# A change to a kernel

A Trainium2 kernel in Tile for eight cores. Each change is traced through the code before it is run; then its result is given, and at the end why.

## The inputs

From the reference program:

~~~python
kernel_name = 'mk_conv_seq_d4_conv_nchw16_8d143f'
~~~

The reference program's inputs, by name, type and shape, before any split over the cores:

~~~text
x: bfloat16 [8, 16, 512, 512]
L0_conv_w1: bfloat16 [16, 16, 3, 3]
L0_conv_b1: bfloat16 [16]
L0_conv_w2: bfloat16 [16, 16, 3, 3]
L0_conv_b2: bfloat16 [16]
L1_conv_w1: bfloat16 [16, 16, 3, 3]
L1_conv_b1: bfloat16 [16]
L1_conv_w2: bfloat16 [16, 16, 3, 3]
L1_conv_b2: bfloat16 [16]
L3_conv_w1: bfloat16 [16, 16, 3, 3]
L3_conv_b1: bfloat16 [16]
L3_conv_w2: bfloat16 [16, 16, 3, 3]
L3_conv_b2: bfloat16 [16]
~~~

## The kernel

This version passes the check below.

~~~python
import numpy as np
import ml_dtypes
import concourse.bass as bass
import concourse.tile as tile
from concourse import mybir
from concourse.libnrt import (
    PhysicalAddress,
    get_dma_mask_from_physical,
    logical_to_physical_core_id,
)
BF = mybir.dt.bfloat16
F32 = mybir.dt.float32
I32 = mybir.dt.int32
ALU = mybir.AluOpType
ACTF = mybir.ActivationFunctionType
AX = mybir.AxisListType
CONVS = ["L0_conv_w1", "L0_conv_w2", "L1_conv_w1", "L1_conv_w2", "L3_conv_w1", "L3_conv_w2"]
BIASES = ["L0_conv_b1", "L0_conv_b2", "L1_conv_b1", "L1_conv_b2", "L3_conv_b1", "L3_conv_b2"]
MAGIC = float(1.5 * 2**23)
def input_shard_spec():
    return {}
def const_tables():
    p = np.arange(128)
    m = np.arange(128)
    cb = np.zeros((128, 648), np.float32)
    cb[:, 0:128] = np.eye(128)
    cb[:, 128:256] = -np.eye(128)
    cb[:96, 256:384] = (p[:96, None] % 16 == m[None, :] % 16)
    cb[:96, 384:390] = (p[:96, None] // 16 == np.arange(6)[None, :])
    cb[:, 392:520] = (p[:, None] // 16 == m[None, :] // 16) & (p[:, None] % 16 == 0)
    cb[:, 520:648] = (p[:, None] // 16 == m[None, :] // 16) & (p[:, None] % 16 == 1)
    cf = np.zeros((128, 128 + 64 + 2), np.float32)
    cf[:, 0:128] = np.eye(128)
    sc = np.arange(64)
    cf[:, 128:192] = (p[:, None] % 16 == sc[None, :] % 16) & (p[:, None] // 32 == sc[None, :] // 16)
    cf[:, 192] = ((p >> 4) & 1) == 0
    cf[:, 193] = ((p >> 4) & 1) == 1
    em = np.ones((8, 128, 12), np.float32)
    q = p >> 5
    r = (p >> 4) & 1
    for c in range(8):
        mt = float(c != 0)
        mb = float(c != 7)
        hm1 = np.where(r == 0, mt, 1.0)
        h31 = np.where(r == 0, 1.0, mb)
        em[c, :, 0] = np.where(q == 0, mt, 1.0)
        em[c, :, 1] = np.where(q == 0, hm1, 1.0)
        em[c, :, 2] = np.where(q == 3, h31, 1.0)
        em[c, :, 3] = np.where(q == 3, mb, 1.0)
        em[c, :, 4] = np.where(q == 2, h31, 1.0)
        em[c, :, 5] = hm1
        em[c, :, 6] = h31
        em[c, :, 7] = mt
        em[c, :, 8] = mb
        em[c, :, 9] = np.where(q == 0, mt, 1.0)
        em[c, :, 10] = np.where(q == 3, mb, 1.0)
        em[c, :, 11] = np.where(q == 0, mt, np.where(q == 3, mb, 1.0))
    return cb.astype(ml_dtypes.bfloat16), cf, em
TA, TB, TC, TD, TE, HM1, H31, MTOP, MBOT, NTOP, NBOT, NTB = range(12)
IDX = {0: 0, 3: 1, 1: 2, 2: 3}
FILL = 20
class Ctx:
    pass
def load_weights(K, ins):
    nc, V, T = K.nc, K.nc.vector, K.nc.tensor
    with K.tc.sbuf_pool(name="pw", bufs=1) as PW:
        w_all = PW.tile([96, 144], BF, name="w_all")
        b_all = PW.tile([96, 1], BF, name="b_all")
        for i in range(6):
            nc.scalar.dma_start(out=w_all[16 * i:16 * i + 16, :], in_=ins[CONVS[i]][:, :, :, :].rearrange("o i a b -> o (i a b)"))
        for i in range(6):
            nc.gpsimd.dma_start(out=b_all[16 * i:16 * i + 16, :], in_=ins[BIASES[i]][:].unsqueeze(1))
        cb, cf = K.cb, K.cf
        wv = w_all[:].rearrange("p (ci t) -> p ci t", t=9)
        wrep = PW.tile([96, 9, 8, 16], BF, name="wrep")
        for rep in range(8):
            V.tensor_copy(wrep[:, :, rep, :], wv.rearrange("p ci t -> p t ci"))
        wt = K.PS.tile([128, 2, 512], F32, name="ps")
        TT = PW.tile([128, 3, 6, 3, 16], F32, name="TT")
        for tap in range(9):
            T.matmul(wt[:, tap // 5, (tap % 5) * 96:(tap % 5) * 96 + 96],
                     lhsT=wrep[:, tap].rearrange("p r c -> p (r c)"), rhs=cb[0:96, 0:96], start=True, stop=True)
        for tap in range(9):
            V.tensor_copy(TT[:, tap // 3, :, tap % 3, :], wt[:, tap // 5, (tap % 5) * 96:(tap % 5) * 96 + 96].rearrange("p (c o) -> p c o", o=16))
        def m(ap):
            return ap.rearrange("p c k o -> p (c k) o")
        W32 = K.W32
        Tk = [m(TT[:, ky]) for ky in range(3)]
        m0, m1 = cf[:, 192:193], cf[:, 193:194]
        tmp = PW.tile([128, 18, 16], F32, name="tmp")
        V.tensor_scalar(tmp[:], Tk[0], m0, None, op0=ALU.mult)
        V.scalar_tensor_tensor(m(W32[:, 0, :, :, 0:16]), Tk[1], m1, tmp[:], op0=ALU.mult, op1=ALU.add)
        V.tensor_scalar(m(W32[:, 0, :, :, 16:32]), Tk[0], m1, None, op0=ALU.mult)
        V.tensor_scalar(m(W32[:, 1, :, :, 0:16]), Tk[2], m0, None, op0=ALU.mult)
        tmp2 = PW.tile([128, 18, 16], F32, name="tmp2")
        V.tensor_scalar(tmp2[:], Tk[1], m0, None, op0=ALU.mult)
        V.scalar_tensor_tensor(m(W32[:, 1, :, :, 16:32]), Tk[2], m1, tmp2[:], op0=ALU.mult, op1=ALU.add)
        bd = PW.tile([96, 6], BF, name="bd")
        V.tensor_scalar(bd[:], cb[0:96, 384:390], b_all[:], None, op0=ALU.mult)
        bt = K.PS.tile([128, 2, 512], F32, name="ps")
        T.matmul(bt[:, 0, 0:6], lhsT=cb[0:96, 256:384], rhs=bd[:], start=True, stop=True)
        V.tensor_copy(K.bv[:], bt[:, 0, 0:6])
def masked_biases(K):
    for l in range(3):
        K.nc.vector.tensor_scalar(K.bm[:, l, :], K.em[:, 0:9], K.bv[:, 2 * l:2 * l + 1], None, op0=ALU.mult)
def conv_mm(K, wl, rows, cols, src, bank):
    for ab in range(2):
        for dx in range(3):
            for t in rows:
                for q in cols:
                    a = src(t, q, ab, dx)
                    if a is None:
                        continue
                    K.nc.tensor.matmul(bank(t)[32 * q:32 * q + 32, :], lhsT=K.W32[32 * t:32 * t + 32, ab, wl, dx, :], rhs=a,
                                       start=(ab == 0 and dx == 0), stop=(ab == 1 and dx == 2), tile_position=(32 * t, 32 * q))
def evac_h(K, l, H, ps2, masks, np_, rows):
    A = K.nc.scalar
    def ev(i0, n, ps, k0, mk):
        o, i = H[0:np_, i0:i0 + n, 1:513], ps[0:np_, k0:k0 + n, :]
        if mk is None:
            A.activation(o, i, ACTF.Relu, bias=K.bv[0:np_, 2 * l:2 * l + 1])
        else:
            A.activation(o, i, ACTF.Relu, bias=K.bm[0:np_, l, mk:mk + 1], scale=K.em[0:np_, mk:mk + 1])
    m0, m3 = masks
    if m0 is None and m3 is None and 3 in rows:
        ev(0, 2, ps2[0], 0, None)
    else:
        ev(0, 1, ps2[0], 0, m0)
        if 3 in rows:
            ev(1, 1, ps2[0], 1, m3)
    if 1 in rows:
        K.alt += 1
        if K.alt % 2 or K.light:
            ev(2, 2, ps2[1], 0, None)
        else:
            K.nc.vector.tensor_scalar(H[0:np_, 2:4, 1:513], ps2[1][0:np_], K.bv[0:np_, 2 * l:2 * l + 1], 0.0, op0=ALU.add, op1=ALU.max)
def evac_res(K, l, pst, n, a, dst, resid, add):
    b2 = K.bv[:, 2 * l + 1:2 * l + 2]
    if a == 0 and not K.light:
        K.nc.vector.scalar_tensor_tensor(dst, pst[0][:, 0:n, :], b2, resid, op0=ALU.add, op1=ALU.add)
    else:
        t = K.RT.tile([128, 2, 512], BF, name="rt")
        K.nc.scalar.activation(t[:, 0:n], pst[a][:, 0:n, :], ACTF.Identity, bias=b2)
        (K.nc.gpsimd if K.light else K.nc.vector).tensor_tensor(dst, t[:, 0:n], resid, op=ALU.add)
def hbank(ps2):
    return lambda s: ps2[IDX[s] // 2][:, IDX[s] % 2, :]
def mm_h(K, wl, rows, cols, src):
    n = 2 if 1 in rows else 1
    ps2 = [K.PS.tile([128, 2, 512], F32, name="ps") for _ in range(n)]
    conv_mm(K, wl, rows, cols, src, hbank(ps2))
    return ps2
B0 = {0: (-3, 3, 4, 3), 1: (-2, 3, 4, 3), 2: (-1, 2, 3, 2)}
B0M = {
    0: {0: (TA, None), 1: (TA, TC), 2: (TB, TD), 3: (None, TD)},
    1: {0: (TA, TC), 1: (TB, TD), 2: (None, None), 3: (None, TE)},
    2: {0: (TB, None), 1: (None, None), 2: (None, TC)},
}
def b0_load(K, idx):
    N0 = K.N0
    for s in range(4):
        lo, hi = (0 if s == 0 else -3), (8 if s == 3 else 11)
        for r in range(2):
            d = N0[32 * s + 16 * r:32 * s + 16 * r + 16]
            K.ldq().dma_start(out=d[:, lo + 3:hi + 3, 1:513], in_=K.xg[r, :, bass.ds(32 * idx + 8 * s + lo, hi - lo), 0, :])
            if s == 0:
                K.ldq().dma_start(out=d[:, 0:3, 1:513], in_=K.xg[r, :, bass.ds((32 * idx + 253) % 256, 3), 0, :])
            if s == 3:
                K.ldq().dma_start(out=d[:, 11:14, 1:513], in_=K.xg[r, :, bass.ds((32 * idx + 32) % 256, 3), 0, :])
def mul(K, ap, col):
    K.nc.vector.tensor_scalar(ap, ap, K.em[0:ap.shape[0], col:col + 1], None, op0=ALU.mult)
def b0_layer(K, l, woff, resid, dst):
    base, step, nv, nu = B0[l]
    Hs = K.H0
    w0 = woff
    def c1(v):
        def src(s, j, ab, dx):
            p = base + step * j + v + ab
            if l == 1 and j == 3 and v >= 2:
                return None
            o = K.n0base(p) + w0 + dx
            return K.N0f[32 * s:32 * s + 32, o:o + 512]
        ps2 = mm_h(K, 2 * l, range(4), range(4), src)
        evac_h(K, l, Hs[v], ps2, B0M[l][v], 96 if (l == 1 and v >= 2) else 128, range(4))
    def c2(u):
        nj = 3 if (l == 1 and u >= 1) else 4
        pst = [K.PS.tile([128, 2, 512], F32, name="ps") for _ in range(2)]
        conv_mm(K, 2 * l + 1, range(nj), range(4),
                lambda j, s, ab, dx: Hs[u + ab][32 * j:32 * j + 32, IDX[s], dx:dx + 512],
                lambda j: pst[j // 2][:, j % 2, :])
        for a in range(2):
            n = min(2, nj - 2 * a)
            evac_res(K, l, pst, n, a, dst(2 * a, n, u), resid(2 * a, n, u), K.nc.vector)
    for v in range(nv):
        c1(v)
        yield "c1"
    for u in range(nu):
        c2(u)
        yield "c2"
def b0_pre(K):
    N0 = K.N0
    mul(K, N0[:, 0:3, 1:513], NTOP)
    mul(K, N0[:, 11:14, 1:513], NBOT)
    def view(l):
        base, step, nv, nu = B0[l]
        def f(j0, n, u):
            i = base + 1 + 3 + u + step * j0
            return N0[:, i:i + step * (n - 1) + 1:step, 1:513]
        return f
    yield from b0_layer(K, 0, 0, view(0), view(0))
    mul(K, N0[:, 1:3, 1:513], NTOP)
    mul(K, N0[:, 11:13, 1:513], NBOT)
    yield from b0_layer(K, 1, 0, view(1), view(1))
def xc_psum(K, m, h):
    ps = K.PL.tile([128, 2, 512], F32, name=K.pln)
    for i in range(2):
        n = K.N0[:, 3 + 4 * m + 2 * h + i]
        K.nc.tensor.matmul(ps[:, i, :], lhsT=K.cb[:, 0:128], rhs=n[:, 1:513], start=True, stop=False)
        K.nc.tensor.matmul(ps[:, i, :], lhsT=K.cb[:, 128:256], rhs=n[:, 0:512], start=False, stop=True)
    return ps
def gmax_to_all(K, col, out):
    V, T = K.nc.vector, K.nc.tensor
    mt = K.PL.tile([128, 2, 512], F32, name=K.pln)
    T.matmul(mt[0:1, 0, 0:128], lhsT=col, rhs=K.cf[:, 0:128], start=True, stop=True)
    g1 = K.P0.tile([1, 1], F32, name=f"g1_{K.uid()}")
    V.tensor_reduce(g1[:], mt[0:1, 0, 0:128], axis=AX.X, op=ALU.max)
    if out is not None:
        bcast(K, g1, out)
    return g1
def bcast(K, g1, out):
    mb = K.PL.tile([128, 2, 512], F32, name=K.pln)
    K.nc.tensor.matmul(mb[:, 0, 0:1], lhsT=K.ones[:], rhs=g1[:], start=True, stop=True)
    K.nc.vector.tensor_copy(out, mb[:, 0, 0:1])
def lsb_consts(K, g, q5):
    V = K.nc.vector
    V.tensor_scalar(q5[:, 0:1], g, float(np.sqrt(2.0)), None, op0=ALU.mult)
    V.tensor_scalar(q5[:, 1:2].bitcast(I32), q5[:, 0:1].bitcast(I32), 0x7F800000, None, op0=ALU.bitwise_and)
    V.tensor_scalar(q5[:, 2:3], q5[:, 1:2], 2.0**-6, None, op0=ALU.mult)
    V.reciprocal(q5[:, 3:4], q5[:, 2:3])
    V.tensor_scalar(q5[:, 3:4], q5[:, 3:4], 1.2, None, op0=ALU.mult)
    V.tensor_scalar(q5[:, 3:4].bitcast(I32), q5[:, 3:4].bitcast(I32), 0x7F800000, None, op0=ALU.bitwise_and)
    V.tensor_scalar(q5[:, 4:5], q5[:, 3:4], q5[:, 3:4], 10.0, op0=ALU.mult, op1=ALU.mult)
    V.tensor_tensor(q5[:, 5:6], q5[:, 2:3], q5[:, 2:3], op=ALU.mult)
def l2(K, L2, q5, gm, known=None):
    nc = K.nc
    V, A, G, T = nc.vector, nc.scalar, nc.gpsimd, nc.tensor
    lsb, inv, thr, l2q = q5[:, 2:3], q5[:, 3:4], q5[:, 4:5], q5[:, 5:6]
    MM = range(2)
    t1, t2, k, k1b, k2b, U = L2.t1, L2.t2, L2.k, L2.k1b, L2.k2b, L2.U
    def fl(a):
        return a.rearrange("p u w -> p (u w)")
    def v8(a):
        return a.rearrange("p u (b w) -> p u b w", w=8)
    def red(eng, o, a):
        eng.tensor_reduce(o, a.rearrange("p u (b w) -> p b u w", w=8), axis=AX.XY, op=ALU.add)
    for m in MM:
        for h in range(2):
            xc = xc_psum(K, m, h)
            A.activation(t1[m][:, 2 * h:2 * h + 2], xc[:], ACTF.Copy)
    if known is None:
        V.tensor_reduce(gm[:, 0:1], fl(t1[0][:]), axis=AX.X, op=ALU.max, apply_absolute_value=True)
        gmax_to_all(K, gm[:, 0:1], L2.gall[:])
        lsb_consts(K, L2.gall[:], q5)
    else:
        lsb_consts(K, known, q5)
    for m in MM:
        V.tensor_scalar(t2[m][:], t1[m][:], inv, MAGIC, op0=ALU.mult, op1=ALU.add)
        V.tensor_scalar(k[:, m], t2[m][:], MAGIC, None, op0=ALU.subtract)
        for ch, kb in ((1, k2b), (0, k1b)):
            for h in range(2):
                pk = K.PL.tile([128, 2, 512], F32, name=K.pln)
                for i in range(2):
                    T.matmul(pk[:, i, :], lhsT=K.cb[:, 392 + 128 * ch:520 + 128 * ch], rhs=k[:, m, 2 * h + i, :], start=True, stop=True)
                A.activation(kb[:, m, 2 * h:2 * h + 2, :], pk[:], ACTF.Copy)
    if known is None:
        V.tensor_reduce(gm[:, 1:2], fl(t1[1][:]), axis=AX.X, op=ALU.max, apply_absolute_value=True)
    for m in MM:
        G.tensor_tensor(t2[m][:], k[:, m], k2b[:, m], op=ALU.mult)
    red(V, U[:, 0, 0], k[:, 0])
    red(V, U[:, 0, 1], k[:, 1])
    for m in MM:
        V.tensor_tensor(t1[m][:], k[:, m], k1b[:, m], op=ALU.mult)
        red(V, U[:, 1, m], t1[m][:])
    for m in MM:
        red(V, U[:, 2, m], t2[m][:])
    sp = K.PL.tile([128, 2, 512], F32, name=K.pln)
    for u in range(3):
        T.matmul(sp[:, 0, 64 * u:64 * u + 64], lhsT=U[:, u].rearrange("p m b -> p (m b)"), rhs=K.cf[:, 128:192], start=True, stop=True)
    Sg = L2.Sg
    V.tensor_copy(Sg[:].rearrange("p u s c -> p (u s c)"), sp[:, 0, 0:192])
    S0, S1, S2 = Sg[:, 0], Sg[:, 1], Sg[:, 2]
    A1, A2, A11, A12, A22 = S0[:, :, 0], S0[:, :, 1], S1[:, :, 0], S2[:, :, 0], S2[:, :, 1]
    cnt = [0]
    def new():
        cnt[0] += 1
        return L2.sc[:, cnt[0] - 1, :]
    def tt(a, b, op, o=None):
        o = new() if o is None else o
        V.tensor_tensor(o, a, b, op=op)
        return o
    def cen(a, x1, x2):
        mm = tt(x1, x2, ALU.mult)
        V.scalar_tensor_tensor(mm, a, 64.0, mm, op0=ALU.mult, op1=ALU.subtract)
        return mm
    def bc(a):
        return a.unsqueeze(2).to_broadcast([128, 4, 16])
    pq = L2.pq
    c1, c2_, u1, u2, u3, u4 = (b[:] for b in L2.bg)
    tt(S0, bc(A1), ALU.mult, u1)
    tt(S0, bc(A2), ALU.mult, u2)
    C11, C12, C22 = cen(A11, A1, A1), cen(A12, A1, A2), cen(A22, A2, A2)
    V.scalar_tensor_tensor(c1, S1, 64.0, u1, op0=ALU.mult, op1=ALU.subtract)
    V.scalar_tensor_tensor(c2_, S2, 64.0, u2, op0=ALU.mult, op1=ALU.subtract)
    Dt = tt(C11, C22, ALU.mult)
    d2 = tt(C12, C12, ALU.mult)
    tt(c1, bc(C22), ALU.mult, u1)
    tt(c2_, bc(C12), ALU.mult, u2)
    tt(Dt, d2, ALU.subtract, Dt)
    tt(c2_, bc(C11), ALU.mult, u3)
    tt(c1, bc(C12), ALU.mult, u4)
    z = new()
    V.tensor_scalar(z, Dt, 0.0, None, op0=ALU.is_equal)
    tt(u1, u2, ALU.subtract, u1)
    tt(Dt, z, ALU.add, Dt)
    tt(u3, u4, ALU.subtract, u3)
    rec = new()
    V.reciprocal(rec, Dt)
    zi = new()
    V.tensor_scalar(zi, z, -1.0, 1.0, op0=ALU.mult, op1=ALU.add)
    zl = new()
    V.tensor_scalar(zl, z, l2q, None, op0=ALU.mult)
    tt(rec, zi, ALU.mult, rec)
    tt(S1, bc(zl), ALU.mult, u2)
    tt(S2, bc(zl), ALU.mult, u4)
    tt(u1, bc(rec), ALU.mult, u1)
    tt(u3, bc(rec), ALU.mult, u3)
    tt(u1, u2, ALU.add, pq[:, 0])
    tt(u3, u4, ALU.add, pq[:, 1])
    def rep(i, src):
        V.tensor_copy(L2.rep[i][:], src.unsqueeze(2).to_broadcast([128, 4, 2, 16]))
    def back(idx, dst, pt, exp=1):
        for i in idx:
            T.matmul(pt[:, 0, 128 * i:128 * i + 128], lhsT=L2.rep[i][:].rearrange("p s r c -> p (s r c)"), rhs=K.cf[:, 0:128], start=True, stop=True)
    rep(0, pq[:, 0])
    rep(1, pq[:, 1])
    pt = K.PL.tile([128, 2, 512], F32, name=K.pln)
    back((0, 1), None, pt)
    A.activation(L2.P[:, 0:2].rearrange("p a b -> p (a b)"), pt[:, 0, 0:256], ACTF.Copy)
    tt(pq[:, 0], bc(A1), ALU.mult, u1)
    tt(pq[:, 1], bc(A2), ALU.mult, u2)
    V.tensor_scalar(zi, zi, 1.0 / 64.0, None, op0=ALU.mult)
    tt(u1, u2, ALU.add, u1)
    tt(S0, bc(z), ALU.mult, u2)
    tt(S0, u1, ALU.subtract, u1)
    tt(u1, bc(zi), ALU.mult, u1)
    tt(u1, u2, ALU.add, pq[:, 2])
    rep(2, pq[:, 2])
    pt = K.PL.tile([128, 2, 512], F32, name=K.pln)
    back((2,), None, pt)
    A.activation(L2.P[:, 2], pt[:, 0, 256:384], ACTF.Copy)
    def b8(i, m):
        return L2.P[:, i, 64 * m:64 * m + 64].unsqueeze(1).unsqueeze(3).to_broadcast([128, 4, 64, 8])
    for m in MM:
        G.tensor_tensor(v8(t2[m][:]), v8(k2b[:, m]), b8(1, m), op=ALU.mult)
    for m in MM:
        V.tensor_tensor(v8(t1[m][:]), v8(k1b[:, m]), b8(0, m), op=ALU.mult)
    nf, f2 = new(), new()
    V.tensor_scalar(nf, C11, 0.0, None, op0=ALU.not_equal)
    V.tensor_scalar(f2, C22, 0.0, None, op0=ALU.not_equal)
    tt(nf, f2, ALU.max, nf)
    for m in MM:
        V.tensor_tensor(v8(t1[m][:]), v8(t1[m][:]), b8(2, m), op=ALU.add)
    for m in MM:
        V.tensor_tensor(t1[m][:], t1[m][:], t2[m][:], op=ALU.add)
        A.activation(fl(t1[m][:]), fl(t1[m][:]), ACTF.Identity, bias=K.magic[:])
        A.activation(fl(k2b[:, m]), fl(t1[m][:]), ACTF.Identity, bias=K.nmagic[:])
        V.tensor_tensor(k1b[:, m], k2b[:, m], k[:, m], op=ALU.subtract)
        A.activation(fl(t2[m][:]), fl(k1b[:, m]), ACTF.Square)
    for m in MM:
        red(V, U[:, 0, m], t2[m][:])
    lp = K.PL.tile([128, 2, 512], F32, name=K.pln)
    T.matmul(lp[:, 0, 0:64], lhsT=U[:, 0].rearrange("p m b -> p (m b)"), rhs=K.cf[:, 128:192], start=True, stop=True)
    V.tensor_scalar(u1.rearrange("p s c -> p (s c)"), lp[:, 0, 0:64], thr, None, op0=ALU.is_le)
    tt(u1, bc(nf), ALU.mult, u1)
    V.tensor_copy(L2.repb[:], u1.unsqueeze(2).to_broadcast([128, 4, 2, 16]))
    mk = k2b
    for m in MM:
        pt = K.PL.tile([128, 2, 512], F32, name=K.pln)
        T.matmul(pt[:, 0, :], lhsT=L2.repb[64 * m:64 * m + 64].rearrange("p s r c -> p (s r c)"),
                 rhs=K.cb[64 * m:64 * m + 64, 64 * m:64 * m + 64].unsqueeze(2).to_broadcast([64, 64, 8]), start=True, stop=True)
        A.activation(mk[:, m, 0, :], pt[:, 0, :], ACTF.Copy)
        V.tensor_tensor(k1b[:, m], k1b[:, m], mk[:, m, 0, :].unsqueeze(1).to_broadcast([128, 4, 512]), op=ALU.mult)
        V.tensor_tensor(k[:, m], k[:, m], k1b[:, m], op=ALU.add)
        V.tensor_scalar(K.rr[:, 1 + 4 * m:5 + 4 * m, :], k[:, m], lsb, None, op0=ALU.mult)
def l2_tiles(pool):
    L = Ctx()
    L.t1 = [pool.tile([128, 4, 512], F32, name=f"t1{m}") for m in range(2)]
    L.t2 = [pool.tile([128, 4, 512], F32, name=f"t2{m}") for m in range(2)]
    L.k = pool.tile([128, 2, 4, 512], BF, name="k")
    L.k1b = pool.tile([128, 2, 4, 512], BF, name="k1b")
    L.k2b = pool.tile([128, 2, 4, 512], BF, name="k2b")
    L.gall = pool.tile([128, 1], F32, name="gall")
    L.repb = pool.tile([128, 4, 2, 16], BF, name="repb")
    for nm, sh in (("U", [128, 3, 2, 64]), ("Sg", [128, 3, 4, 16]), ("sc", [128, 14, 4]), ("pq", [128, 3, 4, 16]), ("P", [128, 3, 128])):
        setattr(L, nm, pool.tile(sh, F32, name=nm))
    L.bg = [pool.tile([128, 4, 16], F32, name=f"bg{i}") for i in range(6)]
    L.rep = [pool.tile([128, 4, 2, 16], F32, name=f"rep{i}") for i in range(3)]
    return L
def run(gen, n=None):
    k = 0
    for _ in gen:
        k += 1
        if n is not None and k >= n:
            return True
    return False
def b0_x3(K):
    V = K.nc.vector
    for a, b in ((3, 7), (7, 11), (2, 3), (11, 12)):
        n = K.N0[:, a:b, 0:512]
        V.tensor_tensor(n, n, K.rr[:, a - 2:b - 2, :], op=ALU.add)
    K.nc.vector.memset(K.N0[:, 2:12, 512:513], 0.0)
    mul(K, K.N0[:, 2:3, 0:512], NTOP)
    mul(K, K.N0[:, 11:12, 0:512], NBOT)
def b0_l3(K):
    def resid(j0, n, u):
        i = 3 + 2 * j0 + u
        return K.N0[:, i:i + 2 * (n - 1) + 1:2, 0:512]
    def dst(j0, n, u):
        i = 2 * j0 + u
        return K.O0[:, i:i + 2 * (n - 1) + 1:2, :]
    yield from b0_layer(K, 2, -1, resid, dst)
def group(tile_, b0, J):
    g = Ctx()
    g.b0, g.J, g.late = b0, J, b0 > 1
    n = 2 + 12 * J * 514
    g.Nf = tile_[:, 0:n]
    g.N = tile_[:, 2:n].rearrange("p (a j w) -> p a j w", j=J, w=514)
    g.base = lambda p, j: 2 + (p * J + j) * 514
    return g
def clear_pads(E, g):
    E.memset(g.Nf[:, 0:2], 0.0)
    E.memset(g.N[:, :, :, 0:1], 0.0)
    E.memset(g.N[:, :, :, 513:514], 0.0)
    E.memset(g.N[32:64, 9:12, :, 1:513], 0.0)
    E.memset(g.N[64:96, 9:12, :, 1:513], 0.0)
def clear_n0(K):
    V = K.nc.vector
    V.memset(K.N0f[:, 0:2], 0.0)
    V.memset(K.N0[:, :, 0:1], 0.0)
    V.memset(K.N0[:, :, 513:514], 0.0)
def load_masks(K, idx):
    K.nc.sync.dma_start(out=K.em[:], in_=K.em_d[bass.ds(idx, 1), :].rearrange("a (p f) -> (a p) f", p=128))
def verdict(K, mm, g8, q5, q5t, flag):
    V = K.nc.vector
    V.tensor_reduce(mm[:, 0:1], g8[:, :, 0], axis=AX.X, op=ALU.max)
    V.tensor_reduce(mm[:, 1:2], g8[:, :, 1], axis=AX.X, op=ALU.min)
    V.tensor_reduce(mm[:, 2:3], g8[:, :, 1], axis=AX.X, op=ALU.max)
    bcast(K, mm[:, 0:1], K.gtrue[:])
    lsb_consts(K, K.gtrue[:], q5t)
    V.tensor_tensor(mm[:, 1:2], mm[:, 1:2], q5t[0:1, 2:3], op=ALU.not_equal)
    V.tensor_tensor(mm[:, 2:3], mm[:, 2:3], q5t[0:1, 2:3], op=ALU.not_equal)
    V.tensor_tensor(mm[:, 1:2], mm[:, 1:2], mm[:, 2:3], op=ALU.max)
    V.tensor_copy(flag, mm[:, 1:2])
def recompute(K, out, rrd, q5t, gm):
    tc, V, S = K.tc, K.nc.vector, K.nc.sync
    outk = out.rearrange("b ch (k s u r) w -> k s r ch u b w", k=8, s=4, r=2)
    def b0(idx):
        clear_n0(K)
        load_masks(K, idx)
        masked_biases(K)
        b0_load(K, idx)
        run(b0_pre(K))
    with tc.sbuf_pool(name="f2", bufs=1) as F2:
        L2 = l2_tiles(F2)
        with tc.For_i(0, 8, 1) as idx:
            b0(idx)
            l2(K, L2, q5t, gm, known=K.gtrue[:])
            for s in range(4):
                S.dma_start(out=rrd[bass.ds(32 * idx + 8 * s, 8)].rearrange("n p w -> p n w"), in_=K.rr[32 * s:32 * s + 32, 1:9, :])
    with tc.sbuf_pool(name="f3", bufs=1) as F3:
        K.O0 = F3.tile([128, 8, 512], BF, name="O0f")
        def put(idx, u, O, b0_, J):
            for s in range(4):
                for r in range(2):
                    S.dma_start(out=outk[bass.ds(idx, 1), s, r, :, u, b0_:b0_ + J, :].rearrange("a c b w -> (a c) b w"), in_=O[32 * s + 16 * r:32 * s + 16 * r + 16])
        with tc.For_i(0, 8, 1) as idx:
            b0(idx)
            for s in range(4):
                lo, hi = (0 if s == 0 else -1), (8 if s == 3 else 9)
                q = slice(32 * s, 32 * s + 32)
                S.dma_start(out=K.rr[q, 1 + lo:1 + hi, :], in_=rrd[bass.ds(32 * idx + 8 * s + lo, hi - lo)].rearrange("n p w -> p n w"))
                if s == 0:
                    S.dma_start(out=K.rr[q, 0, :], in_=rrd[bass.ds((32 * idx + 255) % 256, 1)].rearrange("n p w -> (n p) w"))
                if s == 3:
                    S.dma_start(out=K.rr[q, 9, :], in_=rrd[bass.ds((32 * idx + 32) % 256, 1)].rearrange("n p w -> (n p) w"))
            halo_rows(K)
            b0_x3(K)
            run(b0_l3(K))
            for u in range(8):
                put(idx, u, K.O0[:, u:u + 1, :], 0, 1)
            for b, J in ((1, 4), (5, 3)):
                g = group(K.NA, b, J)
                g.late = True
                clear_pads(V, g)
                sg_load(K, g, idx)
                run(sg_pre(K, g))
                def after(u, g=g, J=J, b=b):
                    o = g.base(u, 0)
                    put(idx, u, g.Nf[:, o:o + 512 * J].rearrange("p (j w) -> p j w", j=J), b, J)
                run(sg_l3(K, g, after))
def halo_rows(K):
    V = K.nc.vector
    V.memset(K.rrh[32:64], 0.0)
    V.memset(K.rrh[64:96], 0.0)
    V.tensor_copy(K.rrh[0:32], K.rr[0:32, 0, :])
    V.tensor_copy(K.rrh[96:128], K.rr[96:128, 9, :])
def sg_load(K, g, idx):
    N, J, b0 = g.N, g.J, g.b0
    def ld(s, r, p0, n, pair):
        d = N[32 * s + 16 * r:32 * s + 16 * r + 16]
        K.ldq().dma_start(out=d[:, p0, :, 1:513], in_=K.xg[r, :, bass.ds(pair, 1), b0:b0 + J, :].rearrange("c a b w -> c (a b) w"))
    if g.late:
        for j in range(J):
            for s in range(4):
                for r in range(2):
                    n = 9 if s < 3 else 8
                    K.ldq().dma_start(out=N[32 * s + 16 * r:32 * s + 16 * r + 16, 0:n, j, 1:513], in_=K.xg[r, :, bass.ds(32 * idx + 8 * s, n), b0 + j, :])
    for u in range(0 if g.late else 9):
        for s in range(4 if u < 8 else 3):
            for r in range(2):
                ld(s, r, u, 1, 32 * idx + 8 * s + u)
    for r in range(2):
        for i in range(3):
            ld(0, r, 9 + i, 1, (32 * idx + 255 - i) % 256)
            ld(3, r, 9 + i, 1, (32 * idx + 32 + i) % 256)
SRC1 = {"h1": {0: (9, 0), 3: (9, 10)}, "h2": {0: (10, 9), 3: (10, 11)}, "h3": {0: (11, 10)}}
for _v in range(8):
    SRC1[_v] = {s: (_v, _v + 1) if _v < 7 or s < 3 else (7, 9) for s in range(4)}
def c2_src(u):
    if u == "h1":
        d = {0: (("h2", 0), ("h1", 0)), 3: ((7, 3), ("h1", 3))}
        return {0: d[0], 1: d[0], 2: d[0], 3: d[3]}
    if u == "h2":
        d = {0: (("h3", 0), ("h2", 0)), 3: (("h1", 3), ("h2", 3))}
        return {0: d[0], 1: d[0], 2: d[0], 3: d[3]}
    if u == 0:
        return {s: ((7, s - 1) if s else ("h1", 0), (0, s)) for s in range(4)}
    return {s: ((u - 1, s), (u, s)) for s in range(4)}
ORDER = {
    0: [("c1", 0), ("c1", 1), ("c2", 1), ("c1", 2), ("c2", 2), ("c1", 3), ("c2", 3), ("c1", 4), ("c2", 4), ("c1", 5), ("c2", 5), ("c1", 6), ("c2", 6),
        ("c1", 7), ("c2", 7), ("c1", "h1"), ("c2", 0), ("c1", "h2"), ("c2", "h1"), ("c1", "h3"), ("c2", "h2")],
    1: [("c1", 1), ("c1", 2), ("c2", 2), ("c1", 3), ("c2", 3), ("c1", 4), ("c2", 4), ("c1", 5), ("c2", 5), ("c1", 6), ("c2", 6), ("c1", 7), ("c2", 7),
        ("c1", 0), ("c2", 1), ("c1", "h1"), ("c2", 0), ("c1", "h2"), ("c2", "h1")],
    2: [("c1", 2), ("c1", 3), ("c2", 3), ("c1", 4), ("c2", 4), ("c1", 5), ("c2", 5), ("c1", 6), ("c2", 6), ("c1", 7), ("c2", 7), ("c1", 0), ("c1", 1),
        ("c2", 1), ("c2", 2), ("c1", "h1"), ("c2", 0)],
}
def hmask(l, v):
    if v == 7:
        return (None, H31)
    return {"h1": (HM1, MBOT), "h2": (MTOP, MBOT), "h3": (MTOP, None)}.get(v, (None, None))
def sg_layer(K, g, l, after=None, dst=None):
    J, woff = g.J, (-1 if l == 2 else 0)
    seq = ORDER[l]
    last = {}
    for i, (kind, u) in enumerate(seq):
        if kind == "c2":
            for pr in c2_src(u).values():
                for (h, _s) in pr:
                    last[h] = i
    where = {}
    for i, (kind, u) in enumerate(seq):
        if kind == "c1":
            H = K.hfree.pop(0)
            where[u] = H
            rows = dict(SRC1[u])
            if (l == 1 and u == "h2") or (l == 2 and u == "h1"):
                rows.pop(3)
            def src(s, j, ab, dx):
                o = g.base(rows[s][ab], j) + woff + dx
                return g.Nf[32 * s:32 * s + 32, o:o + 512]
            order = [s for s in (0, 1, 2, 3) if s in rows]
            ps2 = mm_h(K, 2 * l, order, range(J), src)
            evac_h(K, l, H, ps2, hmask(l, u), 32 * J, rows)
        else:
            sm = c2_src(u)
            pst = [K.PS.tile([128, 2, 512], F32, name="ps") for _ in range(2)]
            conv_mm(K, 2 * l + 1, range(J), range(4),
                    lambda j, s, ab, dx: where[sm[s][ab][0]][32 * j:32 * j + 32, IDX[sm[s][ab][1]], dx:dx + 512],
                    lambda j: pst[j // 2][:, j % 2, :])
            pos = {"h1": 9, "h2": 10}.get(u, u)
            for a in range(2):
                n = min(2, J - 2 * a)
                w0 = 0 if l == 2 else 1
                rs = g.N[:, pos, 2 * a:2 * a + n, w0:w0 + 512]
                d = dst(u)[:, 2 * a:2 * a + n, :] if dst else rs
                evac_res(K, l, pst, n, a, d, rs, K.nc.vector)
            if after:
                after(u)
        yield kind
        for h in [h for h in where if last.get(h, -1) <= i and h in where]:
            if last.get(h, 10**9) <= i:
                K.hfree.append(where.pop(h))
    for h in list(where):
        K.hfree.append(where.pop(h))
def sg_pre(K, g):
    N, J = g.N, g.J
    mul(K, N[:, 9:12, :, 1:513], NTB)
    def edge(u):
        if u == 0:
            for s in range(3):
                K.nc.vector.tensor_copy(N[32 * s:32 * s + 32, 8, :, 1:513], N[32 * s + 32:32 * s + 64, 0, :, 1:513])
    yield from sg_layer(K, g, 0, after=edge)
    mul(K, N[:, 9:11, :, 1:513], NTB)
    yield from sg_layer(K, g, 1)
def sg_max(K, g):
    N, J, V = g.N, g.J, K.nc.vector
    I16 = mybir.dt.int16
    for u in (2, 3, 4, 5, 6, 7, 1, 0):
        t = K.xab[K.xi % 2][:, 0:J]
        K.xi += 1
        V.tensor_tensor(t, N[:, u, :, 1:513], N[:, u, :, 0:512], op=ALU.subtract)
        V.tensor_scalar(t.bitcast(I16), t.bitcast(I16), 0x7FFF, None, op0=ALU.bitwise_and)
        V.tensor_tensor(K.acc[:, 0:J], K.acc[:, 0:J], t, op=ALU.max)
def sg_l3(K, g, after):
    N, J = g.N, g.J
    V = K.nc.vector
    def x3(pos, r):
        n = N[:, pos, :, 0:512]
        V.tensor_tensor(n, n, r.unsqueeze(1).to_broadcast([128, J, 512]), op=ALU.add)
        K.nc.vector.memset(N[:, pos, :, 512:513], 0.0)
    for u in (2, 3, 4, 5, 6, 7, 0):
        x3(u, K.rr[:, 1 + u, :])
        if u == 0:
            for s in range(3):
                V.tensor_copy(N[32 * s:32 * s + 32, 8, :, 0:513], N[32 * s + 32:32 * s + 64, 0, :, 0:513])
    x3(9, K.rrh[:])
    mul(K, N[:, 9, :, 0:512], NTB)
    x3(1, K.rr[:, 2, :])
    def dst(u):
        o = g.base(u, 0)
        return g.Nf[:, o:o + 512 * J].rearrange("p (j w) -> p j w", j=J)
    yield from sg_layer(K, g, 2, after=after, dst=dst)
def kernel(tc, ins, outs):
    nc = tc.nc
    x, out = ins["x"][:, :, :, :], outs[0][:, :, :, :]
    V, A, G, S, T = nc.vector, nc.scalar, nc.gpsimd, nc.sync, nc.tensor
    pid = nc.partition_id()
    cb_np, cf_np, em_np = const_tables()
    cb_d = nc.inline_tensor(cb_np, name="cb")
    cf_d = nc.inline_tensor(cf_np, name="cf")
    em_d = nc.inline_tensor(em_np.reshape(8, 128 * 12), name="em")
    rx = nc.dram_tensor("rx", [8, 16, 512, 512], BF)[:, :, :, :]
    rrd = nc.dram_tensor("rrd", [256, 32, 512], BF)[:, :, :]
    rh = [nc.dram_tensor(f"rh{i}", [8, 32, 512], BF)[:, :, :] for i in range(2)]
    K = Ctx()
    K.nc, K.tc = nc, tc
    K.xg = x.rearrange("b ch (p r) w -> r ch p b w", r=2)
    nid = [0]
    def uid():
        nid[0] += 1
        return nid[0]
    K.uid = uid
    from contextlib import ExitStack
    with ExitStack() as st:
        st.enter_context(tc.manual_schedule(engines={mybir.EngineType.SP}))
        P0 = K.P0 = st.enter_context(tc.sbuf_pool(name="p0", bufs=1))
        K.alt = K.xi = 0
        K.light = False
        K.pln = "pl"
        ps_st = ExitStack()
        K.PS = ps_st.enter_context(tc.psum_pool(name="ps", bufs=3))
        K.PL = ps_st.enter_context(tc.psum_pool(name="pl", bufs=1))
        K.cb = P0.tile([128, 648], BF, name="cb")
        K.cf = P0.tile([128, 194], F32, name="cf")
        K.em = P0.tile([128, 12], F32, name="em")
        K.RT = st.enter_context(tc.sbuf_pool(name="rt", bufs=4))
        K.W32 = P0.tile([128, 2, 6, 3, 32], BF, name="W32")
        K.bv = P0.tile([128, 6], F32, name="bv")
        K.bm = P0.tile([128, 3, 9], F32, name="bm")
        K.ones = P0.tile([1, 128], F32, name="ones")
        K.magic = P0.tile([128, 1], F32, name="magic")
        K.nmagic = P0.tile([128, 1], F32, name="nmagic")
        K.N0f = P0.tile([128, 2 + 14 * 514], BF, name="N0")
        K.n0base = lambda p: 2 + (p + 3) * 514
        K.N0 = K.N0f[:, 2:].rearrange("p (a w) -> p a w", w=514)
        K.rr = P0.tile([128, 10, 512], BF, name="rr")
        K.rrh = P0.tile([128, 512], BF, name="rrh")
        K.acc = P0.tile([128, 4, 512], BF, name="acc")
        K.hfree = [P0.tile([128, 4, 514], BF, name=f"H{i}") for i in range(6)]
        K.H0 = [P0.tile([128, 4, 514], BF, name=f"HB{i}") for i in range(4)]
        groups = []
        def add_group(pool, b0, J):
            g = group(pool.tile([128, 2 + 12 * J * 514], BF, name=f"N_{b0}"), b0, J)
            groups.append(g)
            clear_pads(V if g.late else G, g)
            sg_load(K, g, pid)
        qi = [0]
        qs = [S, A]
        def ldq():
            qi[0] += 1
            return qs[qi[0] % len(qs)]
        K.ldq = ldq
        K.em_d = em_d
        load_masks(K, pid)
        G.dma_start(out=K.cb[:], in_=cb_d[:, :])
        G.dma_start(out=K.cf[:], in_=cf_d[:, :])
        V.memset(K.ones[:], 1.0)
        V.memset(K.magic[:], MAGIC)
        V.memset(K.nmagic[:], -MAGIC)
        V.memset(K.acc[:], 0.0)
        clear_n0(K)
        for t in K.hfree + K.H0:
            V.memset(t[:, :, 0:1], 0.0)
            V.memset(t[:, :, 513:514], 0.0)
        b0_load(K, pid)
        load_weights(K, ins)
        masked_biases(K)
        qs[:] = [S]
        add_group(P0, 1, 4)
        K.NA = groups[0].Nf
        sa = sg_pre(K, groups[0])
        for kind in b0_pre(K):
            pass
        q5 = P0.tile([128, 6], F32, name="q5")
        g8 = P0.tile([1, 8, 2], F32, name="g8")
        mm = P0.tile([1, 4], F32, name="mm")
        q5t = P0.tile([128, 6], F32, name="q5t")
        K.gtrue = P0.tile([128, 1], F32, name="gtrue")
        flag = P0.tile([1, 1], I32, name="flag")
        gm = P0.tile([128, 6], F32, name="gm")
        units = [("b0", None, None)] + [("sg", gi, u) for gi in range(2) for u in (3, 4, 5, 6, 7, 1, 2, 0)]
        done = []
        Osrc = {}
        cst = ExitStack()
        cc = cst.enter_context(tc.collective(replica_groups=[list(range(8))], shared_outs=[rh[0], rh[1], g8[:], rx], sems=2 + len(units)))
        outk = out.rearrange("b ch (k s u r) w -> k s r ch u b w", k=8, s=4, r=2)
        rxk = rx.rearrange("b ch (k s u r) w -> k s r ch u b w", k=8, s=4, r=2)
        outm = out.rearrange("b ch (k u e) w -> ch k u b (e w)", u=8, e=2)
        rxm = rx.rearrange("b ch (k u e) w -> ch k u b (e w)", u=8, e=2)
        def send(us):
            for arm in tc.SwitchCoreId([mybir.EngineType.Pool, mybir.EngineType.SP], n=512):
                r = arm.logical % 8
                node = arm.node_id_4
                me = logical_to_physical_core_id(arm.logical, node)
                root0 = arm.logical - r
                root = logical_to_physical_core_id(root0, node)
                if r == 0:
                    cc.wait_entry_barrier(synchronizes=[])
                for ui in us:
                    kind, gi, u = units[ui]
                    O = Osrc[ui]
                    if kind == "b0":
                        sl = lambda ap, k: ap[k, :, :, :, :, 0, :]
                    else:
                        b0, J = groups[gi].b0, groups[gi].J
                        sl = lambda ap, k: ap[k, :, :, :, u, b0:b0 + J, :]
                    if r:
                        pa = PhysicalAddress.from_phys(root)
                        mask = get_dma_mask_from_physical(me, root)
                        cc.remote_dma(sl(rxk, r), O, remote_sem=cc.sems[2 + ui], pid=pa.pnc, routing_id=pa.rid, dma_engine_mask=mask)
                        continue
                    for s in range(4):
                        for rr_ in range(2):
                            o = O[32 * s + 16 * rr_:32 * s + 16 * rr_ + 16, :]
                            nc.sync.dma_start(out=sl(outk, 0)[s, rr_], in_=o.rearrange("p (j w) -> p j w", w=512))
                    n_eng = sum(bin(get_dma_mask_from_physical(logical_to_physical_core_id(root0 + k, node), root)).count("1") for k in range(1, 8))
                    cc.wait_inc(cc.sems[2 + ui], n_eng, acquire=[sl(rxk, k) for k in range(1, 8)])
                    if kind == "b0":
                        for h in range(4):
                            nc.sync.dma_start(out=outm[4 * h:4 * h + 4, 4:32, :, 0, :].rearrange("c k u w -> c k (u w)"),
                                              in_=rxm[4 * h:4 * h + 4, 4:32, :, 0, :].rearrange("c k u w -> c k (u w)"))
                    else:
                        for j in range(J):
                            nc.sync.dma_start(out=outm[:, 4:32, u, b0 + j, :], in_=rxm[:, 4:32, u, b0 + j, :])
        with tc.sbuf_pool(name="l2p", bufs=1) as L2p:
            l2(K, l2_tiles(L2p), q5, gm)
        cc.remote_dma_broadcast_einops(rh[0].rearrange("r p w -> p r w"), K.rr[0:32, 1, :], remote_sem=cc.sems[0], repeat="R p f -> S p R f")
        cc.remote_dma_broadcast_einops(rh[1].rearrange("r p w -> p r w"), K.rr[96:128, 8, :], remote_sem=cc.sems[0], repeat="R p f -> S p R f")
        cc.wait_inc(cc.sems[0], 32, acquire=[rh[0], rh[1]])
        G.dma_start(out=K.rr[32:128, 0, :], in_=K.rr[0:96, 8, :])
        G.dma_start(out=K.rr[0:96, 9, :], in_=K.rr[32:128, 1, :])
        G.dma_start(out=K.rr[96:128, 9, :], in_=rh[0][bass.ds((pid + 1) % 8, 1)].rearrange("a p w -> (a p) w"))
        G.dma_start(out=K.rr[0:32, 0, :], in_=rh[1][bass.ds((pid + 7) % 8, 1)].rearrange("a p w -> (a p) w"))
        halo_rows(K)
        K.light = True
        run(sa, FILL)
        K.light = False
        PB = cst.enter_context(tc.sbuf_pool(name="pb", bufs=1, reuse_waits="tile"))
        K.O0 = PB.tile([128, 8, 512], BF, name="O0")
        K.xab = [PB.tile([128, 4, 512], BF, name=f"xab{i}") for i in range(2)]
        ps_st.close()
        K.pln = "ps"
        K.PS = K.PL = st.enter_context(tc.psum_pool(name="ps4", bufs=4, reuse_waits="tile"))
        b0_x3(K)
        run(b0_l3(K))
        Osrc[0] = K.O0[:].rearrange("p a w -> p (a w)")
        run(sa)
        add_group(PB, 5, 3)
        sg_max(K, groups[0])
        for gi in range(2):
            g = groups[gi]
            if gi:
                run(sg_pre(K, g))
                sg_max(K, g)
            def after(u, g=g, gi=gi):
                o = g.base(u, 0)
                Osrc[1 + 8 * gi + [3, 4, 5, 6, 7, 1, 2, 0].index(u)] = g.Nf[:, o:o + 512 * g.J]
            run(sg_l3(K, g, after))
        V.tensor_reduce(gm[:, 2:3], K.acc[:], axis=AX.XY, op=ALU.max)
        V.tensor_tensor(gm[:, 0:1], gm[:, 0:1], gm[:, 1:2], op=ALU.max)
        V.tensor_tensor(gm[:, 0:1], gm[:, 0:1], gm[:, 2:3], op=ALU.max)
        g1 = gmax_to_all(K, gm[:, 0:1], None)
        mine = P0.tile([1, 2], F32, name="mine")
        V.tensor_copy(mine[:, 0:1], g1[:])
        V.tensor_copy(mine[:, 1:2], q5[0:1, 2:3])
        for ui in range(len(units)):
            if ui == len(units) - 3:
                cc.remote_dma_broadcast_einops(g8[:], mine[:], remote_sem=cc.sems[1], repeat="R p f -> S p R f")
                cc.wait_inc(cc.sems[1], 16, acquire=[g8[:]])
                verdict(K, mm, g8, q5, q5t, flag[:])
            send([ui])
        cst.close()
        bad = nc.values_load(flag[0:1, 0:1], min_val=0, max_val=1)
        with tc.If(bad > 0):
            recompute(K, out, rrd, q5t, gm)
~~~

## The check

Each version is built for the chip and then run in the instruction-level simulator with its race detector on. The run must end, and the outputs must be finite and agree with the reference within bounds. A version can fail by a data race, a semaphore race, a deadlock, NaN or inf, wrong values, a read of memory that it has not written, or a refusal by the build. The simulator fills memory that was never written with NaN and refuses most reads of bytes that still belong to an earlier tile. Tile gives a tile its slot at its first write; tiles of one tag take their slots in the order in which the code first writes them, while other ready work may be reordered; a deadlock over slots is found when the kernel is built.

## Change 1, to the kernel above

~~~diff
--- before.py
+++ after.py
@@ -58,7 +58,7 @@
     return cb.astype(ml_dtypes.bfloat16), cf, em
 TA, TB, TC, TD, TE, HM1, H31, MTOP, MBOT, NTOP, NBOT, NTB = range(12)
 IDX = {0: 0, 3: 1, 1: 2, 2: 3}
-FILL = 20
+FILL = 13
 class Ctx:
     pass
 def load_weights(K, ins):
@@ -440,8 +440,6 @@
     E.memset(g.Nf[:, 0:2], 0.0)
     E.memset(g.N[:, :, :, 0:1], 0.0)
     E.memset(g.N[:, :, :, 513:514], 0.0)
-    E.memset(g.N[32:64, 9:12, :, 1:513], 0.0)
-    E.memset(g.N[64:96, 9:12, :, 1:513], 0.0)
 def clear_n0(K):
     V = K.nc.vector
     V.memset(K.N0f[:, 0:2], 0.0)
@@ -478,6 +476,7 @@
                 S.dma_start(out=rrd[bass.ds(32 * idx + 8 * s, 8)].rearrange("n p w -> p n w"), in_=K.rr[32 * s:32 * s + 32, 1:9, :])
     with tc.sbuf_pool(name="f3", bufs=1) as F3:
         K.O0 = F3.tile([128, 8, 512], BF, name="O0f")
+        K.xab = [F3.tile([128, 4, 512], BF, name=f"xf{i}") for i in range(2)]
         def put(idx, u, O, b0_, J):
             for s in range(4):
                 for r in range(2):
@@ -603,6 +602,8 @@
         K.hfree.append(where.pop(h))
 def sg_pre(K, g):
     N, J = g.N, g.J
+    for q in (32, 64):
+        (K.nc.vector if g.late else K.nc.gpsimd).memset(N[q:q + 32, 9:12, :, 1:513], 0.0)
     mul(K, N[:, 9:12, :, 1:513], NTB)
     def edge(u):
         if u == 0:
@@ -611,15 +612,13 @@
     yield from sg_layer(K, g, 0, after=edge)
     mul(K, N[:, 9:11, :, 1:513], NTB)
     yield from sg_layer(K, g, 1)
-def sg_max(K, g):
+def sg_max(K, g, u):
     N, J, V = g.N, g.J, K.nc.vector
-    I16 = mybir.dt.int16
-    for u in (2, 3, 4, 5, 6, 7, 1, 0):
-        t = K.xab[K.xi % 2][:, 0:J]
-        K.xi += 1
-        V.tensor_tensor(t, N[:, u, :, 1:513], N[:, u, :, 0:512], op=ALU.subtract)
-        V.tensor_scalar(t.bitcast(I16), t.bitcast(I16), 0x7FFF, None, op0=ALU.bitwise_and)
-        V.tensor_tensor(K.acc[:, 0:J], K.acc[:, 0:J], t, op=ALU.max)
+    t = K.xab[K.xi % 2][:, 0:J]
+    K.xi += 1
+    (V if g.late else K.nc.gpsimd).tensor_tensor(t, N[:, u, :, 1:513], N[:, u, :, 0:512], op=ALU.subtract)
+    K.nc.scalar.activation(t, t, ACTF.Abs)
+    V.tensor_tensor(K.acc[:, 0:J], K.acc[:, 0:J], t, op=ALU.max)
 def sg_l3(K, g, after):
     N, J = g.N, g.J
     V = K.nc.vector
@@ -628,12 +627,14 @@
         V.tensor_tensor(n, n, r.unsqueeze(1).to_broadcast([128, J, 512]), op=ALU.add)
         K.nc.vector.memset(N[:, pos, :, 512:513], 0.0)
     for u in (2, 3, 4, 5, 6, 7, 0):
+        sg_max(K, g, u)
         x3(u, K.rr[:, 1 + u, :])
         if u == 0:
             for s in range(3):
                 V.tensor_copy(N[32 * s:32 * s + 32, 8, :, 0:513], N[32 * s + 32:32 * s + 64, 0, :, 0:513])
     x3(9, K.rrh[:])
     mul(K, N[:, 9, :, 0:512], NTB)
+    sg_max(K, g, 1)
     x3(1, K.rr[:, 2, :])
     def dst(u):
         o = g.base(u, 0)
@@ -795,12 +796,10 @@
         Osrc[0] = K.O0[:].rearrange("p a w -> p (a w)")
         run(sa)
         add_group(PB, 5, 3)
-        sg_max(K, groups[0])
         for gi in range(2):
             g = groups[gi]
             if gi:
                 run(sg_pre(K, g))
-                sg_max(K, g)
             def after(u, g=g, gi=gi):
                 o = g.base(u, 0)
                 Osrc[1 + 8 * gi + [3, 4, 5, 6, 7, 1, 2, 0].index(u)] = g.Nf[:, o:o + 512 * g.J]
~~~

### Trace

1. Inventory of the diff.
 - `FILL = 13`: how many yields `run(sa, FILL)` consumes with `K.light` True. It touches H tiles, tags "ps" and "rt", and `K.alt`.
 - `clear_pads` loses two memsets of group rows 9..11 on partitions 32..95.
 - `recompute` adds `K.xab`, two tiles "xf0"/"xf1" of [128,4,512] BF in F3.
 - `sg_pre` gains those memsets, on Vector if `g.late`, else on GpSimd.
 - `sg_max` takes one `u`. The subtract goes to GpSimd or Vector, and the int16 mask becomes an in-place ScalarE `Abs`. `xab` and `acc` are touched.
 - `sg_l3` calls `sg_max` before each `x3`.
 - The main body drops its two whole-group `sg_max` calls.

2. FILL. Where does `sa` stop? `ORDER[0]` has 21 entries. The 13th yield is index 12, `("c2", 6)`, after both `evac_res` calls of that step. Every PSUM tile of the step has already been written and read, so `ps_st.close()` meets no tile that a later instruction still needs. On resumption `mm_h` reads `K.PS` afresh and uses "ps4". The pending `hfree.append` happens on resumption. In between only `b0_l3` runs, and it uses `K.H0`, not `K.hfree`. Its H contents are therefore safe.

3. Could `hfree` run dry? Its pops and appends follow `seq` alone, so moving the pause changes no count. Early in the layer H(0) is kept for `("c2", 1)` and `("c2", 0)`, and each later c1 adds one H while each c2 frees one. The pause point does not enter.

4. Steps 13..19 now run with light False. For a=0 they use `scalar_tensor_tensor` from PSUM with one PSUM tensor, one SBUF tensor and a [128,1] scalar. That is legal on Vector, and it drops one bf16 rounding. The "rt" tag sees fewer allocations, each written by `A.activation` and read by the next add, so no slot is held across the pause. `edge(0)` sits at index 16 and still follows `("c2", 0)`.

5. The moved memsets. Does anything read rows 9..11 of partitions 32..95 between `add_group` and `sg_pre`? `sg_pre` is a generator, so its body begins at `run(sa, FILL)`, after `l2`. Before that only `sg_load` touches the tile. `ld(0, r, 9 + i...)` writes partitions 0..31 and `ld(3, ...)` writes 96..127. The u loop writes rows 0..8. There is no read and no overwrite.

6. First read: `mul(K, N[:, 9:12, :, 1:513], NTB)` comes right after the loop `for q in (32, 64)`. Partitions 32..63 and 64..95 are covered by the memsets, and the outer quadrants by DMA. Columns 0 and 513 are still cleared in `clear_pads`. Nothing there is left unwritten.

7. Does the later memset wipe wanted data? It runs once, before layer 0, and layer outputs to positions 9 and 10 come afterwards. The second `mul` on 9:11 has no memset before it. In `recompute`, `g.late = True` precedes `sg_pre`, so Vector does it for both groups over the shared `K.NA`. The order is `clear_pads`, `sg_load`, memset, `mul`. Group (5,3) has a different layout, but `g.N` addresses its own rows 9..11, so the zeros land where its reads are.

8. Engine order for group 0: GpSimd memset, then Vector `mul`. Both touch one tile, so Tile records the dependency and emits the semaphore. The memset may come after the Pool DMAs and possibly the collective wait. That wait needs only broadcasts already issued, so there is no cycle.

9. `sg_max` against `x3`. Trip u=2: the subtract reads N[:,2,:,1:513] and N[:,2,:,0:512]. Then `x3(2)` adds `rr` into 0:512 and zeroes column 512. The subtract precedes the write in program order, and the WAR is tracked across GpSimd and Vector. Trip u=7 is the same on row 7. Trip u=0 reads row 0, then `x3(0)`, then the copy to row 8. After that come row 9, `sg_max(K, g, 1)` and `x3(1)`.

10. Does any earlier trip spoil a row not yet measured? `x3(u)` writes row u only, and the copies write row 8. `dst(u)` writes from `g.base(u,0)` for 512*J elements, less than the 514*J row, and only once `sg_layer` starts. All eight rows 2..7, 0, 1 are measured before it. Column 0 is the zero pad at each read, as the difference requires. The set of values entering `acc` is unchanged.

11. Operands. GpSimd reads two bf16 SBUF tensors and writes bf16 SBUF, with no PSUM. Both inputs start at partition 0. Each Q7 core stays in its own 16 partitions, so the Trainium skill's warning about Pool instructions reading another core's partitions does not bite. `Abs` on ScalarE takes [128,J,512] bf16 in place over an identical pattern. The skill names abs as filler in every table set. Its omitted bias is the same call form as `Square` in `l2`.

12. Is `Abs` equal to the 0x7FFF mask? For finite bf16 it clears the sign exactly, and a difference computed in fp32 and rounded to bf16 is the same on either engine. `acc` starts at `V.memset(K.acc[:], 0.0)`, so the maximum matches.

13. Slot reuse in `xab`. Call k writes `xab[k % 2]`; subtract, Abs and max form a chain. Call k+2 must wait for max k, across Vector and GpSimd, which is a tracked WAR on one tile. Group 1 uses [:,0:3], all of it written before it is read.

14. Who defines `K.xab` at each call? In the main body the PB tiles exist before the first `sg_l3`. In `recompute`, `cst.close()` has freed PB, but F3 rebinds `K.xab` before the loop. The first access of each loop trip is the Vector subtract, a write. F3 holds 8 KiB + 8 KiB; F2, closed earlier, held over 56 KiB in the same room. `K.acc` lives in P0, open until `st` ends. Growing it there is harmless, since `gm[:, 2:3]` was reduced earlier.

15. Reduction order: `V.tensor_reduce(gm[:, 2:3], K.acc[:]...)` follows both `run(sg_l3...)`, so all 16 contributions are in. `verdict` and the sends are untouched.

16. Weighing. No fault was found. The riskiest new access is the GpSimd read of row u that `x3(u)` then overwrites on Vector. It is closed by `sg_max(K, g, u)` standing before `x3(u, K.rr[:, 1 + u, :])` on the same tracked tile. Next is the late zeroing of rows 9..11, closed by its place ahead of the first `mul`. The residual doubt is builder or simulator handling of `Abs` or of the new tiles inside the If. The forecast is a pass.

Verdict before the run: it passes the check (chance of passing: 90 in 100).

### Result

The version passed the check.

## Why change 1 passed

A near version deadlocked:

~~~text
concourse.bass_interp.DeadlockException: Deadlock detected!
Core 0, ins I-34446, BassTilePoolBoundary (release boundary of pool pb) from kernel.py::819 deadlocked waiting for instruction I-46445, InstTensorTensor from kernel.py::618 to complete in instruction I-34446
Core 0, ins I-34446, BassTilePoolBoundary (release boundary of pool pb) from kernel.py::819 deadlocked waiting for instruction I-41794, InstTensorTensor from kernel.py::618 to complete in instruction I-34446
Core 0, ins I-34446, BassTilePoolBoundary (release boundary of pool pb) from kernel.py::819 deadlocked waiting for instruction I-46442, InstTensorTensor from kernel.py::620 to complete in instruction I-34446
[cut]
~~~

From that version to this one:

~~~diff
--- before.py
+++ after.py
@@ -477,4 +477,5 @@
     with tc.sbuf_pool(name="f3", bufs=1) as F3:
         K.O0 = F3.tile([128, 8, 512], BF, name="O0f")
+        K.xab = [F3.tile([128, 4, 512], BF, name=f"xf{i}") for i in range(2)]
         def put(idx, u, O, b0_, J):
             for s in range(4):
~~~

The place most likely to break is the fallback path. After this change `sg_l3` calls `sg_max(K, g, u)`, and `recompute` runs `sg_l3` inside `tc.If(bad > 0)`. `sg_max` takes `t = K.xab[K.xi % 2][:, 0:J]`. In the main body `K.xab` is made from `PB`, and `cst.close()` releases that pool before `recompute` is traced. The added line `K.xab = [F3.tile([128, 4, 512], BF, name=f"xf{i}") for i in range(2)]` rebinds the name to live tiles, so no fallback instruction touches a tile of pool pb.

The near version lacks only that line. Its message has the release boundary of pool pb (I-34446) waiting for `InstTensorTensor` instructions such as I-46442 and I-46445. They are a max and a subtract of `sg_max` in `recompute`. Counted from the diff's hunk headers, less the one added line, line 618 is the subtract, 620 is the max and 819 is `cst.close()`. The numbers of all three awaited instructions are above the boundary's, and after `cst.close()` only `recompute` calls `sg_max`. They stand inside `tc.If(bad > 0)`, whose pools f2 and f3 take pb's freed bytes and so wait for this boundary, while the boundary waits for them: it cannot complete. The rule, a release waits for every accessor of its tiles, comes from the message and the code.

The kernel before the change was protected differently: `sg_max` was called only in the main body, before `cst.close()`, and `recompute` never touched `K.xab`.

On a chip. No chip run of this version is shown, and a pass in the simulator leaves that open.

The trace in hindsight. The forecast was right. Step 14 decided it: "`cst.close()` has freed PB, but F3 rebinds `K.xab` before the loop". It did not name the deadlock that the rebinding prevents.

Three steps are too broad in their wording, and their conclusions stand. Step 1 says that `sg_l3` calls `sg_max` before each `x3`, but `x3(9, K.rrh[:])` has no such call. Step 2 says that only `b0_l3` runs during the pause, but `b0_x3` runs too; it uses no H tile. Step 5 says that only `sg_load` touches the tile before `sg_pre`, but `clear_pads` writes its pads first.

Step 3 is false in "each c2 frees one". By `last`, `("c2", 1)` in `ORDER[0]` frees none, and `("c2", "h2")` frees three: h1, h2 and h3. Its conclusion about the pause stands.

Step 8 is loose in "possibly the collective wait": `cc.wait_inc` by default executes nothing and itself holds no engine. Later accesses to `rh[0]` and `rh[1]`, such as the Pool DMAs into `K.rr`, wait for the count.

The pass settles, for the checker only, the doubt about `Abs` and the doubt whether the new tiles inside the If are accepted. It does not show that the run took the If, so it says nothing sure about the values the fallback would compute.

To carry over. When a helper that uses a tile held on a shared object is moved into a routine with a second caller, check at each call that the tile's pool is still open. Here the fallback runs after `cst.close()` and needs its own `K.xab`.
